# A change to a kernel

A Trainium2 kernel in raw Bass. Each change is traced through the code before it is run; then its result is given, and at the end why.

## The inputs

From the reference program:

~~~python
kernel_name = 'mk_hybrid_d1_jaxref_r8_64bb93'
~~~

The reference program's inputs, by name, type and shape:

~~~text
L0_attn_a_x: float32 [8, 512, 128]
L0_attn_a_Wq: float32 [128, 128]
L0_attn_a_Wk: float32 [128, 128]
L0_attn_a_Wv: float32 [128, 128]
L0_attn_a_Wb: float32 [16, 128]
L0_attn_a_Wo: float32 [128, 128]
L0_attn_a_conv_q: float32 [128, 4]
L0_attn_a_conv_k: float32 [128, 4]
L0_attn_a_conv_v: float32 [128, 4]
L0_attn_a_o_norm_w: float32 [8]
L0_attn_b_Wq: float32 [128, 128]
L0_attn_b_Wk: float32 [128, 128]
L0_attn_b_Wv: float32 [128, 128]
L0_attn_b_Wo: float32 [128, 128]
L0_attn_b_bo: float32 [128]
L0_ffn_Wg: float32 [128, 8]
L0_ffn_W1: float32 [8, 128, 256]
L0_ffn_W2: float32 [8, 256, 128]
~~~

## The kernel

This version passes the check below. Parts that the changes do not touch are left out, as marked.

~~~python
from contextlib import ExitStack
import concourse.bass as bass
from concourse import mybir
F32 = mybir.dt.float32
F32R = mybir.dt.float32r
ALU = mybir.AluOpType
ACT = mybir.ActivationFunctionType
AX_X = mybir.AxisListType.X
B, L, D = 8, 512, 128
H, HD = 16, 8
KC = 4
E, FF = 8, 256
EV = E // 2
CH = 64
NCH = L // CH
NT = B * CH
J = NT // 128
# ... lines 18 to 22 left out
HV = HD + 1
# ... lines 24 to 26 left out
def due(count):
    return not isinstance(count, int) or count > 0
# ... lines 29 to 35 left out
def build(nc, d, out):
    with ExitStack() as ctx:
        def sb(name, shape, dtype=F32):
            return ctx.enter_context(nc.sbuf_tensor(name, shape, dtype))
        def sem(name):
            return ctx.enter_context(nc.semaphore(name))
# ... lines 42 to 47 left out
        wqkv = sb("wqkv", [128, 3, D])
        wtap_h = sb("wtap_h", [128, 3 * KC + 1, D], F32R)
        wtap_l = sb("wtap_l", [128, 3 * KC + 1, D], F32R)
        wo_a = sb("wo_a", [128, D])
        onorm = sb("onorm", [128, 1])
        wo_n = sb("wo_n", [128, D])
        wqk_b = sb("wqk_b", [128, 2, D])
        wv_b = sb("wv_b", [128, 2, NP * HD])
        wo_b = sb("wo_b", [128, D])
        bo_row = sb("bo_row", [1, D])
        ones_row = sb("ones_row", [1, 128])
        wg = sb("wg", [128, E])
        w1_h = sb("w1_h", [128, E, FF], F32R)
        w1_l = sb("w1_l", [128, E, FF], F32R)
        w2 = sb("w2", [128, E, FC, D])
        eps_ln = sb("eps_ln", [128, 1])
        eps_on = sb("eps_on", [128, 1])
        eps_l2 = sb("eps_l2", [128, 1])
        neg_l2 = sb("neg_l2", [128, 1])
        one_col = sb("one_col", [128, 1])
        x_in = sb("x_in", [128, J, D])
        bn6 = sb("bn6", [128, J, 6])
        mv = sb("mv", [128, J, 2])
# ... lines 71 to 82 stand in the diff
        beta_p = sb("beta_p", [128, CH])
        q_p = sb("q_p", [128, HD, CH])
        k_p = sb("k_p", [128, HD, CH])
        wv = sb("wv", [128, 2 * HD, CH])
        kk = sb("kk", [128, HD, PAIRS, NB])
        kdot = sb("kdot", [128, PAIRS, NB])
        wv_part = sb("wv_part", [128, 2 * HD, BS - 1, NB])
        nw = sb("nw", [128, HD, CH])
        prod_mem = sb("prod_mem", [128, CH * HD * HV])
        prod = prod_mem[:].rearrange("p (t m e) -> p t m e", t=CH, m=HD)
        wtap = prod_mem[:, 0:(3 * KC + 1) * D].rearrange("p (k f) -> p k f", f=D)
# ... lines 94 to 108 left out
        x_r = sb("x_r", [128, J, D])
        bn6f = sb("bn6f", [128, J, 6])
        mvf = sb("mvf", [128, J, 2])
        rstdf = sb("rstdf", [128, J])
        xf = sb("xf", [128, J, D])
# ... lines 114 to 130 left out
        x2 = sb("x2", [128, J, D])
        x_odd = sb("x_odd", [128, J, D])
        y_odd = sb("y_odd", [128, J, D])
        y_even = sb("y_even", [128, J, D])
        x_b = sb("x_b", [128, J, D])
        x_keep = x_in
# ... lines 137 to 141 left out
        att_size, ktok_size, state_size = 2 * NP * 2 * CH, B * D, B * H * HV
# ... lines 143 to 149 left out
        lin_at = [slice(oq_size + NT * k, oq_size + NT * (k + 1)) for k in range(3)]
        lin = oq_mem[:, lin_at[0]].rearrange("p (j d) -> p j d", j=J)
        linT = oq_mem[:, lin_at[1]]
        x3 = oq_mem[:, lin_at[2]].rearrange("p (j d) -> p j d", j=J)
        bank = ctx.enter_context(nc.psum_tensor("bank", [128, 8, 512], F32))
        TB, QB, KB, MB, XB, ZB, YB = 0, 1, 2, 3, 4, 5, 7
        s_qkv = nc.dram_tensor("s_qkv", [NCH, 3, B, D, CH], F32, kind="Internal").ap()
        s_beta = nc.dram_tensor("s_beta", [NCH, B, H, CH], F32, kind="Internal").ap()
        s_o = nc.dram_tensor("s_o", [B, H, HD, CH], F32, kind="Internal").ap()
        s_x = nc.dram_tensor("s_x", [NCH, 128, J * D], F32, kind="Internal").ap()
        go, w_loaded, taps_ready = sem("go"), sem("w_loaded"), sem("taps_ready")
# ... lines 161 to 168 stand in the diff
        projected, sig_exp, sig_log = sem("projected"), sem("sig_exp"), sem("sig_log")
        sig_ready, beta_exp, beta_log = sem("sig_ready"), sem("beta_exp"), sem("beta_log")
        beta_ready, silu_ready = sem("beta_ready"), sem("silu_ready")
        squared, norms, norm_max = sem("squared"), sem("norms"), sem("norm_max")
        norm_log, norm_ready, qk_ready = sem("norm_log"), sem("norm_ready"), sem("qk_ready")
        qkv_stored, kv_loaded, q_loaded = sem("qkv_stored"), sem("kv_loaded"), sem("q_loaded")
        pre, kdot_ready = sem("pre"), sem("kdot_ready")
        taken, step, o_part = sem("taken"), sem("step"), sem("o_part")
        qk_ready_p, qdot_signed, qdot_ready = sem("qk_ready_p"), sem("qdot_signed"), sem("qdot_ready")
        oq_cleared, o_summed = sem("oq_cleared"), sem("o_summed")
        o_stored, o_loaded = sem("o_stored"), sem("o_loaded")
# ... lines 180 to 182 left out
        xr_ready, bnf_done, mvf_ready = sem("xr_ready"), sem("bnf_done"), sem("mvf_ready")
        rstdf_log, rstdf_ready, xf_ready = sem("rstdf_log"), sem("rstdf_ready"), sem("xf_ready")
# ... lines 185 to 216 left out
        def _(sp):
            def load_x(c):
                taken = held(sp, J * c)
                sp.wait_ge(go, 1)
                if due(taken):
                    sp.wait_ge(xn_ready, taken)
                sp.dma_start(x_in[:].rearrange("p j d -> p (j d)"), d["x"][c]).then_inc(x_loaded, 16)
            def pairs_out(c):
# ... lines 225 to 227 left out
                sp.wait_ge(silu_ready, three)
# ... lines 229 to 252 left out
            def heads_out(c):
# ... lines 254 to 268 left out
                sp.dma_start(x_r[:].rearrange("p j d -> p (j d)"), d["x"][c]).then_inc(xr_loaded, 16)
# ... lines 270 to 274 left out
            def load_mid(c):
# ... lines 276 to 280 left out
                sp.dma_start(x_b[:].rearrange("p j d -> p (j d)"), s_x[c]).then_inc(xb_loaded, 16)
# ... lines 282 to 287 left out
            for dst, src in WEIGHTS[:PREP_W]:
                sp.dma_start(dst, src).then_inc(prep_loaded, 16)
            load_x(1)
            for dst, src in WEIGHTS[PREP_W:]:
                sp.dma_start(dst, src).then_inc(w_loaded, 16)
# ... lines 293 to 339 left out
        def _(pool):
# ... lines 341 to 343 left out
            nc.gpsimd.memset(eps_ln[:], LN_EPS).then_inc(pool_ready, 1)
# ... lines 345 to 381 left out
            def delta_queries(c):
                pool.wait_ge(q_loaded, 16 * (c + 1))
                pool.wait_ge(taken, TAKES * (c + 1))
                tt(qk[:, :, 0], q_step[:, :, 0], kp_step[:, :, 0], ALU.mult).then_inc(qk_ready_p, 1)
                tt(qk[:, :, 1:3], bc(q_step[:, :, 1], 2, 2), kp_step[:, :, 2:4], ALU.mult).then_inc(qk_ready_p, 1)
                tt(qk[:, :, 3], q_step[:, :, 2], kp_step[:, :, 3], ALU.mult).then_inc(qk_ready_p, 1)
# ... lines 388 to 407 left out
                    tt(oq[:, :, j, :, HD], u[:, n, k], bc(qdot[:, k, n], 2, HD), ALU.mult).then_inc(o_part, 1)
                pool.wait_ge(o_part, at + 2)
                tt(oq[:, :, 1, :, HD], later[:, 0], later[:, 1], ALU.add).then_inc(o_part, 1)
            def moe_add(n, e):
                pool.wait_ge(odd_scaled, EV * n + e // 2 + 1)
                if e > 3:
                    pool.wait_ge(odd_added, EV * n + e // 2 - 1)
                tt(x_odd[:], x_odd[:], y_odd[:], ALU.add).then_inc(odd_added, 1)
            def moe_finish(n):
                moe_add(n, E - 1)
                pool.wait_ge(odd_added, EV * n + EV - 1)
# ... lines 419 to 428 stand in the diff
                    moe_add(i - 2, 3)
                delta_outputs(i, 1)
                if moe:
                    moe_add(i - 2, 5)
                    moe_finish(i - 2)
                delta_outputs(i, 2)
            delta_keys(0)
            delta_solve(0)
            pool.wait_ge(w1_split, 2)
            for g in range(2):
                column = oq_mem[:, oq_size * g:oq_size * (g + 1)].rearrange("p (n j m d) -> p n j m d", j=BS, m=HD, d=HD + 1)
                nc.gpsimd.memset(column[:, :, BS - 1, :, HD], 0.0).then_inc(oq_cleared, 1)
            step1(0, moe=False)
            step1(1, moe=False)
            with pool.Fori(2, NCH - 1) as i:
                step1(i)
            step1(NCH - 1, ahead=False)
            with pool.Fori(NCH - 2, 2 * NCH) as n:
                moe_add(n, 3)
                moe_add(n, 5)
# ... lines 449 to 472 stand in the diff
                    act.wait_ge(projected, 4 * c)
                if not first:
                    for x in (xnT_h, xnT_l):
                        nc.scalar.copy(x[:, :, 0:KC - 1], x[:, :, CH:CH + KC - 1]).then_inc(halo_kept, 1)
                    act.wait_ge(halo_kept, 2 * c)
                nc.scalar.copy(xnT_h[:, :, KC - 1:], bank[:, TB, :].rearrange("p (b t) -> p b t", b=B)
                               ).then_inc(xnT_ready, 1)
            def prep_sigmoid(c, z):
                src = bank[:, (QB, KB, QB)[z], :]
                act.wait_ge(projected, 4 * c + z + 1)
                nc.scalar.activation(sig[:, z], src, ACT.Exp, scale=-1.0).then_inc(sig_exp, 1)
                act.wait_ge(sig_exp, 3 * c + z + 1)
                nc.scalar.activation(sig[:, z], sig[:, z], ACT.Ln, bias=one_col[:]).then_inc(sig_log, 1)
                act.wait_ge(sig_log, 3 * c + z + 1)
                nc.scalar.activation(sig[:, z], sig[:, z], ACT.Exp, scale=-1.0).then_inc(sig_ready, 1)
            def prep_beta(c):
# ... lines 489 to 491 left out
                nc.scalar.activation(beta_T[:], bank[0:H, KB, :], ACT.Exp, scale=-1.0).then_inc(beta_exp, 1)
                act.wait_ge(beta_exp, c + 1)
                nc.scalar.activation(beta_T[:], beta_T[:], ACT.Ln, bias=one_col[0:H]).then_inc(beta_log, 1)
                act.wait_ge(beta_log, c + 1)
                nc.scalar.activation(beta_T[:], beta_T[:], ACT.Exp, scale=-1.0).then_inc(beta_ready, 1)
            def prep_square(c):
                act.wait_ge(silu_ready, 3 * c + 2)
                nc.scalar.activation(sq, qkv[:, 0:2], ACT.Square).then_inc(squared, 1)
            def prep_norm(c):
                act.wait_ge(norms, c + 1)
                nc.scalar.activation(rqk[:], bank[:, QB:QB + 2, :], ACT.Relu, bias=neg_l2[:]).then_inc(norm_max, 1)
                act.wait_ge(norm_max, c + 1)
                nc.scalar.activation(rqk[:], rqk[:], ACT.Ln, bias=eps_l2[:]).then_inc(norm_log, 1)
                act.wait_ge(norm_log, c + 1)
                nc.scalar.activation(rqk[:], rqk[:], ACT.Exp, scale=-0.5).then_inc(norm_ready, 1)
            def out_square(c):
                act.wait_ge(o_loaded, 16 * (c + 1))
                nc.scalar.activation(osq[:], o_T[:], ACT.Square).then_inc(o_squared, 1)
            def out_norm(c):
                act.wait_ge(o_norms, c + 1)
# ... lines 512 to 519 stand in the diff
            def moe_xfT(n):
                act.wait_ge(xf_transposed, n + 1)
                if due(n):
                    act.wait_ge(xT_rest, n)
                nc.scalar.copy(xfT[:], bank[:, MB, :]).then_inc(xfT_ready, 1)
            def moe_exp(n):
                act.wait_ge(lsub_ready, n + 1)
                nc.scalar.activation(pexp[:].rearrange("p j e -> p (j e)"), lsub[:].rearrange("p j e -> p (j e)"),
                                     ACT.Exp).then_inc(pexp_ready, 1)
            def moe_split(n):
                act.wait_ge(xfT_ready, n + 1)
                if due(FC * E * n):
                    act.wait_ge(z_ready, FC * E * n)
                nc.scalar.copy(xT_h[:], xfT[:]).then_inc(xT_ready, 1)
            def moe_expert(n, e):
                if due(E * n + e - 1):
                    act.wait_ge(y_part, E * n + e - 1)
                for f in range(FC):
# ... lines 538 to 553 stand in the diff
                    act.wait_ge(gate_taken, n + 1)
                if e % 2 == 0:
                    if due(EV * n + e // 2):
                        act.wait_ge(added, EV * n + e // 2)
                elif e == 1:
                    if due(n):
                        act.wait_ge(x2_stored, 16 * n)
                elif e > 3:
                    act.wait_ge(odd_added, EV * n + e // 2 - 1)
                for j in range(J):
                    last = nc.scalar.activation((x_odd if e == 1 else y_odd if e % 2 else y_even)[:, j],
                                                bank[:, (XB, YB)[e % 2], 128 * j:128 * j + 128], ACT.Copy,
                                                scale=gate_now[:, j, e:e + 1])
                last.then_inc((even_scaled, odd_scaled)[e % 2], 1)
            def step1(i, prep=True, out=True, moe=True):
                c, o, n = i + 2, i - 1, i - 2
                if moe:
                    moe_expert(n, 0)
                    moe_exp(n)
# ... lines 573 to 579 stand in the diff
                    moe_scale(n, 1)
                if prep:
                    prep_xnT(c)
                if out:
                    out_square(o)
                if moe:
                    moe_expert(n, 3)
                    moe_scale(n, 2)
                if prep:
                    prep_sigmoid(c, 0)
                if out:
                    out_norm(o)
                if moe:
                    moe_expert(n, 4)
                    moe_scale(n, 3)
                if prep:
                    prep_sigmoid(c, 1)
                if moe:
# ... lines 598 to 604 stand in the diff
                if prep:
                    prep_sigmoid(c, 2)
                if out:
                    moe_xfT(o)
                if moe:
                    moe_scale(n, 5)
                if prep:
                    prep_beta(c)
                    prep_square(c)
                if moe:
                    moe_expert(n, 7)
                if out:
                    moe_split(o)
                if moe:
                    moe_scale(n, 6)
                if prep:
                    prep_norm(c)
                if moe:
                    moe_scale(n, 7)
            def lin_xT(c):
                act.wait_ge(xn_transposed, NCH + c + 1)
# ... lines 626 to 628 left out
            def lin_exp(c):
                act.wait_ge(phi_low, c + 1)
                nc.scalar.activation(phi_min[:], phi_min[:], ACT.Exp).then_inc(phi_exp, 1)
# ... lines 632 to 642 left out
                    if half == 0:
                        if due(c):
                            act.wait_ge(state_parts, c)
                    nc.scalar.copy(k_tok[:, 4 * half:4 * half + 4], bank[:, (MB, TB)[half], :].rearrange(
                        "p (b f) -> p b f", b=4)).then_inc(ktok_ready, 1)
            def lin_outT(c):
                act.wait_ge(lin_transposed, c + 1)
                nc.scalar.copy(linT, bank[:, MB, :]).then_inc(linT_ready, 1)
            nc.scalar.preload_act_table_set("natural_log_exp_and_others")
            act.wait_ge(go, 1)
            act.wait_ge(pool_ready, POOL_ALL)
# ... lines 654 to 664 stand in the diff
            prep_beta(0)
            prep_square(0)
            prep_xnT(1)
            prep_norm(0)
            for z in range(3):
                prep_sigmoid(1, z)
            prep_beta(1)
            prep_square(1)
            act.wait_ge(w_loaded, 16 * (len(WEIGHTS) - PREP_W))
            nc.scalar.copy(w1_h[:], w1).then_inc(w1_split, 1)
            prep_norm(1)
            step1(0, out=False, moe=False)
            step1(1, moe=False)
            step1(2)
            with act.Fori(3, NCH - 2) as i:
                step1(i)
            for i in range(NCH - 2, NCH):
# ... lines 682 to 690 stand in the diff
                moe_scale(n, 0)
                moe_expert(n, 2)
                moe_scale(n, 1)
# ... lines 694 to 700 stand in the diff
                if lin:
                    lin_outT(i)
# ... lines 703 to 709 stand in the diff
                    lin_xT(i + 1)
                moe_scale(n, 6)
                if lin:
                    moe_xfT(n + 1)
                    moe_split(n + 1)
                if pre:
# ... lines 716 to 727 stand in the diff
            moe_expert(n, 3)
            lin_xT(0)
            moe_scale(n, 2)
            moe_expert(n, 4)
            moe_scale(n, 3)
            lin_exp(0)
            moe_expert(n, 5)
            moe_scale(n, 4)
            out_square(o)
            moe_expert(n, 6)
            out_norm(o)
# ... lines 739 to 747 stand in the diff
            step2(0)
            with act.Fori(1, NCH - 1) as i:
                step2(i)
            step2(NCH - 1, pre=False)
            step2(NCH, lin=False, pre=False)
        @block.tensor
        def _(pe):
            def prep_transpose(c):
                pe.wait_ge(xn_ready, J * (c + 1))
                if due(c):
                    pe.wait_ge(xnT_ready, c)
                for j in range(J):
                    last = nc.tensor.transpose(bank[:, TB, 128 * j:128 * j + 128], xn[:, j], ident[:])
                last.then_inc(xn_transposed, 1)
# ... lines 762 to 767 left out
            def prep_project(c, z):
# ... lines 769 to 774 left out
                else:
                    pe.wait_ge(silu_ready, 3 * c + 1)
                split_matmul(bank[:, (QB, KB, QB)[z], :],
                             [(KC * z + k, slice(k, k + CH)) for k in range(KC)]).then_inc(projected, 1)
            def prep_beta(c):
                pe.wait_ge(silu_ready, 3 * c + 2)
                split_matmul(bank[:, KB, :], [(3 * KC, slice(KC - 1, KC - 1 + CH))]).then_inc(projected, 1)
            def prep_norms(c):
                pe.wait_ge(squared, c + 1)
                pe.wait_ge(silu_ready, 3 * c + 3)
# ... lines 785 to 801 left out
            def moe_transpose(n):
                pe.wait_ge(xf_ready, J * (n + 1))
                for j in range(J):
                    last = nc.tensor.transpose(bank[:, MB, 128 * j:128 * j + 128], xf[:, j], ident[:])
# ... lines 806 to 837 left out
            def moe_expert(n, e):
                moe_up(n, e)
                if e >= 1:
                    moe_down(n, e - 1)
            def step1(i, prep=True, out=True, moe=True):
                c, o, n = i + 2, i - 1, i - 2
                for e in range(3):
                    if moe:
                        moe_expert(n, e)
                if prep:
                    prep_transpose(c)
                if moe:
                    moe_expert(n, 3)
# ... lines 851 to 854 left out
                if moe:
                    moe_expert(n, 4)
# ... lines 857 to 860 left out
                if moe:
                    moe_expert(n, 5)
                if prep:
                    prep_project(c, 2)
                if moe:
                    moe_expert(n, 6)
# ... lines 867 to 870 left out
                if moe:
                    moe_expert(n, 7)
# ... lines 873 to 988 left out
            def step2(i, lin=True, pre=True):
# ... lines 990 to 997 left out
                moe_expert(n, 2)
# ... lines 999 to 1001 left out
                moe_expert(n, 3)
# ... lines 1003 to 1006 left out
                moe_expert(n, 4)
# ... lines 1008 to 1031 left out
            for e in range(3):
                moe_expert(n, e)
            lin_pre(0)
            moe_expert(n, 3)
            lin_project(0)
            for e in range(4, 6):
                moe_expert(n, e)
            out_norms(o)
            moe_expert(n, 6)
            out_project(o)
            moe_expert(n, 7)
            moe_down(n, E - 1)
            moe_transpose(o)
            moe_route(o)
            step2(0)
            with pe.Fori(1, NCH - 1) as i:
                step2(i)
            step2(NCH - 1, pre=False)
            step2(NCH, lin=False, pre=False)
        @block.vector
# ... lines 1052 to 1077 stand in the diff
                   xnT_h[:, :, KC - 1:].bitcast(F32), ALU.subtract).then_inc(xnT_rest, 1)
            def prep_silu(c, z):
                dve.wait_ge(sig_ready, 3 * c + z + 1)
                if z == 0:
                    if due(16 * 4 * c):
                        dve.wait_ge(qkv_stored, 16 * 4 * c)
                tt(qkv[:, z], bank[:, (QB, KB, QB)[z], :], sig[:, z], ALU.mult).then_inc(silu_ready, 1)
            def prep_qk(c):
                dve.wait_ge(norm_ready, c + 1)
                stt(qkv[:, 0], qkv[:, 0], QSCALE, rqk[:, 0], ALU.mult, ALU.mult).then_inc(qk_ready, 1)
                tt(qkv[:, 1], qkv[:, 1], rqk[:, 1], ALU.mult).then_inc(qk_ready, 1)
# ... lines 1089 to 1120 left out
            def delta_kdot(c):
                dve.wait_ge(pre, PRE_OPS * c + BS)
                red(kdot[:], kk[:].rearrange("p d k n -> p k n d"), AX_X, ALU.add).then_inc(kdot_ready, 1)
# ... lines 1124 to 1130 left out
            def delta_sum(c, g):
                first, end = O_GROUPS[g]
                dve.wait_ge(o_part, GROUP_OPS * (NG * c + g + 1))
                dve.wait_ge(oq_cleared, 2)
                if g == 0:
                    if due(c):
                        dve.wait_ge(o_stored, 16 * c)
                red(o_p[:, :, BS * first:BS * end].rearrange("p m t -> p t m"),
                    oq_mem[:, oq_size * (g % 2):oq_size * (g % 2) + (end - first) * BS * HD * (HD + 1)].rearrange(
                        "p (t m d) -> p t m d", m=HD, d=HD + 1), AX_X, ALU.add).then_inc(o_summed, 1)
            def out_on(c):
                dve.wait_ge(o_rnorm, c + 1)
                tt(on[:], o_T[:], orn[:], ALU.mult).then_inc(on_ready, 1)
            def out_residual(c):
# ... lines 1145 to 1156 stand in the diff
                    if due(n):
                        dve.wait_ge(xf_transposed, n)
                normed(xf, src, mvf, rstdf, j, xf_ready)
            def moe_logits(n):
                dve.wait_ge(routed, n + 1)
                lp = bank[:, MB, 0:J * E].rearrange("p (j e) -> p j e", j=J)
                nc.vector.tensor_copy(logit[:], lp).then_inc(route, 1)
                red(lmax[:], lp, AX_X, ALU.max).then_inc(route, 1)
            def moe_above(n):
                dve.wait_ge(route, 9 * n + 2)
                tt(lsub[:], logit[:], bc(lmax[:], 2, E), ALU.subtract).then_inc(lsub_ready, 1)
# ... lines 1168 to 1215 left out
            def moe_add(n, e, src=x2):
                dve.wait_ge(even_scaled, EV * n + e // 2 + 1)
                if e:
                    dve.wait_ge(added, EV * n + e // 2)
                elif due(EV * n):
                    dve.wait_ge(odd_added, EV * n)
                tt(x2[:], y_even[:], src if src is x3 else src[:], ALU.add).then_inc(added, 1)
            dve.wait_ge(prep_loaded, 16 * PREP_W)
            tt(wtap[:, 0:3 * KC].rearrange("p (z k) f -> p z k f", k=KC), bc(wqkv[:], 2, KC),
               wtap[:, 0:3 * KC].rearrange("p (z k) f -> p z k f", k=KC), ALU.mult).then_inc(taps_scaled, 1)
            dve.wait_ge(pool_ready, POOL_ALL)
            dve.wait_ge(taps_split, 1)
            tt(wtap_l[:], wtap, wtap_h[:].bitcast(F32), ALU.subtract).then_inc(taps_split, 1)
# ... lines 1229 to 1239 stand in the diff
                    elif blk == 15 and gap == 3:
                        prep_qk(c)
                if moe:
                    if blk == 0:
                        if gap == 0:
                            moe_level(n)
                        elif gap == 1:
                            moe_ranks(n)
                        elif gap == 2:
                            moe_pick(n)
                        else:
                            moe_pick_sum(n)
                    elif blk == 1:
                        if gap == 0:
                            moe_pick_inverse(n)
                        elif gap == 1:
                            moe_weights(n)
                        elif gap == 2:
                            moe_take(n)
                    elif (blk, gap) in ((3, 0), (8, 0), (12, 1), (15, 0)):
                        e = 2 * (3, 8, 12, 15).index(blk)
                        moe_add(n, e, x2 if e else x_r)
                if ahead and blk == 5 and gap == 0:
                    delta_kdot(i + 1)
                if blk == 6 and gap == 0:
                    delta_qdot(i)
                elif blk == 6 and gap == 1:
# ... lines 1267 to 1287 stand in the diff
                        if gap == 1:
                            moe_logits(o)
                        elif gap == 2:
                            moe_above(o)
                        elif gap == 3:
                            moe_ties(o)
            def step1(i, prep=True, out=True, moe=True, ahead=True, first=False):
                delta_take(i, first)
                for blk in range(NB):
                    delta_products(i, blk, first)
                    between(i, blk, 0, prep, out, moe, ahead)
                    delta_u(i, blk)
                    between(i, blk, 1, prep, out, moe, ahead)
                    delta_outer(i, blk)
# ... lines 1302 to 1324 stand in the diff
            step1(1, moe=False)
            step1(2)
            with dve.Fori(3, NCH - 2) as i:
                step1(i)
            step1(NCH - 2, prep=False)
# ... lines 1330 to 1336 stand in the diff
                    dve.wait_ge(xn_transposed, NCH + c)
                for j in range(J):
                    normed(xn, x_b, mv, rstd, j, xn_ready)
            def lin_phi_low(c):
                dve.wait_ge(qk_projected, c + 1)
                ts(phi_min[:], bank[:, QB:QB + 2, :], 0.0, None, ALU.min).then_inc(phi_low, 1)
            def lin_phi(c):
                dve.wait_ge(phi_exp, c + 1)
                for r in range(2):
                    stt(phi_k[:, :, r], bank[:, KB, :].rearrange("p (b t) -> p b t", b=B), 0.0,
                        phi_min[:, 1].rearrange("p (b t) -> p b t", b=B), ALU.max, ALU.add).then_inc(phi_ready, 1)
# ... lines 1348 to 1359 left out
            def lin_out(c, j):
                dve.wait_ge(numer, J * c + j + 1)
                src = bank[:, (TB, MB)[j % 2], 0:H * HV].rearrange("p (h e) -> p h e", h=H)
                ts(den[:, j], src[:, :, HD], LIN_EPS, None, ALU.add).then_inc(den_ready, 1)
# ... lines 1364 to 1366 left out
                tt(lin[:, j].rearrange("p (h e) -> p h e", h=H), src[:, :, 0:HD], bc(rden[:, j], 2, HD), ALU.mult
# ... lines 1368 to 1370 left out
                for k in range(3):
                    nb = min(3, B - 3 * k)
                    tt(dstate[:, 3 * k:3 * k + nb].rearrange("p b h e -> p b (h e)"),
                       bank[:, k, 0:nb * H * HV].rearrange("p (b f) -> p b f", b=nb),
                       bc(state_mask[:].rearrange("p h e -> p (h e)"), 1, nb), ALU.mult).then_inc(state_masked, 1)
                dve.wait_ge(state_masked, 3 * (c + 1))
                tt(state[:], state[:], dstate, ALU.add).then_inc(state_ready, 1)
            def lin_residual(c):
                dve.wait_ge(lin_projected, c + 1)
                dve.wait_ge(kept, c + 1)
                if due(c):
# ... lines 1382 to 1388 stand in the diff
                nc.vector.tensor_copy(x_keep[:], x_b[:]).then_inc(kept, 1)
            def step2(i, lin=True, pre=True, src=x3):
                n = NCH + i - 1
                moe_take(n)
                if lin:
                    lin_att(i, 0)
                moe_add(n, 0, src)
                if lin:
                    lin_att(i, 1)
                    lin_out(i, 0)
                if lin:
# ... lines 1400 to 1417 left out
                if lin:
                    for j in range(J):
                        moe_xn(n + 1, x3, j)
                moe_add(n, 6)
                if lin:
                    moe_split(n + 1)
                if pre:
                    lin_phi_low(i + 1)
                if lin:
                    moe_rank(n + 1)
                if pre:
                    lin_phi(i + 1)
                if lin:
                    moe_gate(n + 1)
            o, n = NCH - 1, NCH - 2
            moe_level(n)
            moe_ranks(n)
            moe_gate(n)
            moe_take(n)
            lin_pre(0)
# ... lines 1438 to 1443 stand in the diff
            lin_phi(0)
            moe_add(n, 4)
# ... lines 1446 to 1454 stand in the diff
            step2(0, src=x_r)
            with dve.Fori(1, NCH - 1) as i:
                step2(i)
            step2(NCH - 1, pre=False)
            step2(NCH, lin=False, pre=False)
def kernel(**inputs):
    import numpy as np
    import concourse.bacc as bacc
    from concourse.bass_utils import run_bass_kernel_spmd
    def a(name):
        return np.asarray(inputs["L0_" + name])
    f = np.float32
    def rows(x):
        x = x.reshape(J, 2, NCH, CH, D).transpose(2, 1, 3, 0, 4)
        return np.ascontiguousarray(x.reshape(NCH, 128, J * D))
    p = np.arange(128)
    convs = np.stack([a("attn_a_conv_q").T, a("attn_a_conv_k").T, a("attn_a_conv_v").T])
    arrays = {
        "x": rows(a("attn_a_x")),
        "wqkv": np.stack([a("attn_a_Wq").T, a("attn_a_Wk").T, a("attn_a_Wv").T], axis=1),
        "conv": np.broadcast_to(convs[None], (128, 3, KC, D)).reshape(128, 3 * KC, D),
        "wbeta": np.pad(a("attn_a_Wb").T, ((0, 0), (0, D - H))),
# ... lines 1477 to 1479 left out
        "wv_b": a("attn_b_Wv").T.reshape(D, NP, 2, HD).transpose(0, 2, 1, 3).reshape(D, 2, NP * HD),
# ... lines 1481 to 1484 left out
        "w2": a("ffn_W2").reshape(E, FC, 128, D).transpose(2, 0, 1, 3),
# ... lines 1486 to 1496 left out
    out = nc.dram_tensor("out_x", (NCH, 128, J * D), F32, kind="ExternalOutput").ap()
    build(nc, d, out)
    r = run_bass_kernel_spmd(nc, [{"in_" + k: v for k, v in arrays.items()}], core_ids=[0])
    y = r.results[0]["out_x"].reshape(NCH, 2, CH, J, D).transpose(3, 1, 0, 2, 4)
    return np.ascontiguousarray(y.reshape(B, L, D))
~~~

## The check

Each version is built for the chip and then run in the instruction-level simulator with its race detector on. The run must end, and the outputs must be finite and agree with the reference within bounds. A version can fail by a data race, a semaphore race, a deadlock, NaN or inf, wrong values, a read of memory that it has not written, or a refusal by the build. The simulator fills memory that was never written with NaN and refuses most reads of bytes that still belong to an earlier tile.

## Change 1, to the kernel above

~~~diff
--- before.py
+++ after.py
@@ -71,12 +71,15 @@
         rstd = sb("rstd", [128, J])
         xn = sb("xn", [128, J, D])
         neg_mean = sb("neg_mean", [128, J])
+        square_sum = sb("square_sum", [128, J])
         neg_meanf = sb("neg_meanf", [128, J])
+        square_sumf = sb("square_sumf", [128, J])
         xnT_h = sb("xnT_h", [128, B, KC - 1 + CH], F32R)
         xnT_l = sb("xnT_l", [128, B, KC - 1 + CH], F32R)
         sig = sb("sig", [128, 3, NT])
         qkv = sb("qkv", [128, 3, NT])
         beta_T = sb("beta_T", [H, NT])
+        squares = sig[:, 2].rearrange("p (j d) -> p j d", j=J)
         sq = sig[:, 0:2]
         rqk = sb("rqk", [128, 2, NT])
         pin = sb("pin", [128, 2, HD, CH])
@@ -161,8 +164,8 @@
         pool_ready = sem("pool_ready")
         x_loaded, bn_done, mv_ready = sem("x_loaded"), sem("bn_done"), sem("mv_ready")
         rstd_log, rstd_ready, xn_ready = sem("rstd_log"), sem("rstd_ready"), sem("xn_ready")
-        mean_negated, xn_centred = sem("mean_negated"), sem("xn_centred")
-        meanf_negated, xf_centred = sem("meanf_negated"), sem("xf_centred")
+        mean_ready, xn_centred, xn_squared = sem("mean_ready"), sem("xn_centred"), sem("xn_squared")
+        meanf_ready, xf_centred, xf_squared = sem("meanf_ready"), sem("xf_centred"), sem("xf_squared")
         xn_transposed, xnT_ready, halo_kept = sem("xn_transposed"), sem("xnT_ready"), sem("halo_kept")
         xnT_rest, taps_scaled, prep_loaded = sem("xnT_rest"), sem("taps_scaled"), sem("prep_loaded")
         taps_split, w1_split = sem("taps_split"), sem("w1_split")
@@ -419,10 +422,9 @@
                 pool.wait_ge(added, EV * (n + 1))
                 tt(x_odd[:], x_odd[:], x2[:], ALU.add).then_inc(odd_added, 1)
             def step1(i, ahead=True, moe=True):
+                delta_queries(i)
                 if ahead:
                     delta_keys(i + 1)
-                delta_queries(i)
-                if ahead:
                     delta_solve(i + 1)
                 delta_outputs(i, 0)
                 if moe:
@@ -449,24 +451,36 @@
                 moe_finish(n)
         @block.scalar
         def _(act):
-            def prep_rstd(c):
+            def norm_rows(src, dst, neg_mean, square_sum, rstd, c, mean_ready, centred, squared, log, ready, done):
+                for j in range(J):
+                    nc.scalar.activation(dst[:, j], src[:, j], ACT.Copy, scale=-1.0 / D, accum_out=neg_mean[:, j:j + 1]
+                                         ).then_inc(mean_ready, 1)
+                for j in range(J):
+                    act.wait_ge(mean_ready, J * c + j + 1)
+                    nc.scalar.activation(dst[:, j], src[:, j], ACT.Identity, bias=neg_mean[:, j:j + 1]).then_inc(centred, 1)
+                for j in range(J):
+                    act.wait_ge(centred, J * c + j + 1)
+                    nc.scalar.activation(squares[:, j], dst[:, j], ACT.Square, accum_out=square_sum[:, j:j + 1]
+                                         ).then_inc(squared, 1)
+                act.wait_ge(squared, J * (c + 1))
+                nc.scalar.activation(rstd[:], square_sum[:], ACT.Ln, bias=eps_ln[:], scale=1.0 / D).then_inc(log, 1)
+                act.wait_ge(log, c + 1)
+                nc.scalar.activation(rstd[:], rstd[:], ACT.Exp, scale=-0.5).then_inc(ready, 1)
+                act.wait_ge(ready, c + 1)
+                for j in range(J):
+                    nc.scalar.activation(dst[:, j], dst[:, j], ACT.Copy, scale=rstd[:, j:j + 1]).then_inc(done, 1)
+            def prep_xn(c):
+                act.wait_ge(x_loaded, 16 * (c + 1))
+                if due(c):
+                    act.wait_ge(xn_transposed, c)
+                    act.wait_ge(silu_ready, 3 * c)
+                norm_rows(x_in, xn, neg_mean, square_sum, rstd, c, mean_ready, xn_centred, xn_squared, rstd_log, rstd_ready,
+                          xn_ready)
+            def lin_rstd(c):
                 act.wait_ge(mv_ready, J * (c + 1))
                 nc.scalar.activation(rstd[:], mv[:, :, 1], ACT.Ln, bias=eps_ln[:]).then_inc(rstd_log, 1)
-                act.wait_ge(rstd_log, c + 1)
+                act.wait_ge(rstd_log, NCH + c + 1)
                 nc.scalar.activation(rstd[:], rstd[:], ACT.Exp, scale=-0.5).then_inc(rstd_ready, 1)
-            def prep_xn(c):
-                if due(J * c):
-                    act.wait_ge(xn_ready, J * c)
-                if due(c):
-                    act.wait_ge(xn_transposed, c)
-                nc.scalar.activation(neg_mean[:], mv[:, :, 0], ACT.Copy, scale=-1.0).then_inc(mean_negated, 1)
-                act.wait_ge(mean_negated, c + 1)
-                for j in range(J):
-                    nc.scalar.activation(xn[:, j], x_in[:, j], ACT.Identity, bias=neg_mean[:, j:j + 1]).then_inc(xn_centred, 1)
-                act.wait_ge(rstd_ready, c + 1)
-                for j in range(J):
-                    act.wait_ge(xn_centred, J * c + j + 1)
-                    nc.scalar.activation(xn[:, j], xn[:, j], ACT.Copy, scale=rstd[:, j:j + 1]).then_inc(xn_ready, 1)
             def prep_xnT(c, first=False):
                 act.wait_ge(xn_transposed, c + 1)
                 if due(4 * c):
@@ -512,8 +526,8 @@
                 nc.scalar.activation(orn[:], bank[:, MB, :], ACT.Ln, bias=eps_on[:], scale=1.0 / HD).then_inc(o_log, 1)
                 act.wait_ge(o_log, c + 1)
                 nc.scalar.activation(orn[:], orn[:], ACT.Exp, scale=-0.5).then_inc(o_rnorm, 1)
-            def moe_rstd(n):
-                act.wait_ge(mvf_ready, J * (n + 1))
+            def lin_rstdf(n):
+                act.wait_ge(mvf_ready, J * (n - NCH + 1))
                 nc.scalar.activation(rstdf[:], mvf[:, :, 1], ACT.Ln, bias=eps_ln[:]).then_inc(rstdf_log, 1)
                 act.wait_ge(rstdf_log, n + 1)
                 nc.scalar.activation(rstdf[:], rstdf[:], ACT.Exp, scale=-0.5).then_inc(rstdf_ready, 1)
@@ -538,16 +552,11 @@
                     act.wait_ge(z_ready, FC * (E * n + e) + f + 1)
                     nc.scalar.activation(hid[:, e % 2, f], bank[:, ZB + f, :], ACT.Relu).then_inc(hid_ready, 1)
             def moe_xf(n):
+                act.wait_ge(xr_ready, n + 1)
                 if due(n):
                     act.wait_ge(xf_transposed, n)
-                nc.scalar.activation(neg_meanf[:], mvf[:, :, 0], ACT.Copy, scale=-1.0).then_inc(meanf_negated, 1)
-                act.wait_ge(meanf_negated, n + 1)
-                for j in range(J):
-                    nc.scalar.activation(xf[:, j], x_r[:, j], ACT.Identity, bias=neg_meanf[:, j:j + 1]).then_inc(xf_centred, 1)
-                act.wait_ge(rstdf_ready, n + 1)
-                for j in range(J):
-                    act.wait_ge(xf_centred, J * n + j + 1)
-                    nc.scalar.activation(xf[:, j], xf[:, j], ACT.Copy, scale=rstdf[:, j:j + 1]).then_inc(xf_ready, 1)
+                norm_rows(x_r, xf, neg_meanf, square_sumf, rstdf, n, meanf_ready, xf_centred, xf_squared, rstdf_log,
+                          rstdf_ready, xf_ready)
             def moe_scale(n, e):
                 act.wait_ge(y_part, E * n + e + 1)
                 if e == 0:
@@ -573,7 +582,6 @@
                     moe_expert(n, 1)
                     moe_expert(n, 2)
                 if prep:
-                    prep_rstd(c)
                     prep_xn(c)
                 if moe:
                     moe_scale(n, 0)
@@ -598,7 +606,6 @@
                     moe_expert(n, 5)
                     moe_scale(n, 4)
                 if out:
-                    moe_rstd(o)
                     moe_xf(o)
                 if moe:
                     moe_expert(n, 6)
@@ -654,11 +661,9 @@
             act.wait_ge(prep_loaded, 16 * PREP_W)
             act.wait_ge(taps_scaled, 1)
             nc.scalar.copy(wtap_h[:], wtap).then_inc(taps_split, 1)
-            prep_rstd(0)
             prep_xn(0)
             prep_xnT(0, first=True)
             prep_sigmoid(0, 0)
-            prep_rstd(1)
             prep_xn(1)
             for z in range(1, 3):
                 prep_sigmoid(0, z)
@@ -682,9 +687,10 @@
                 step1(i, prep=False)
             def step2(i, lin=True, pre=True):
                 n = NCH + i - 1
+                moe_expert(n, 0)
+                moe_scale(n - 1, 7)
                 if lin:
                     lin_v(i)
-                moe_expert(n, 0)
                 moe_expert(n, 1)
                 if lin:
                     lin_ktok(i)
@@ -694,7 +700,7 @@
                 moe_expert(n, 3)
                 moe_scale(n, 2)
                 if pre:
-                    prep_rstd(NCH + i + 1)
+                    lin_rstd(i + 1)
                 moe_expert(n, 4)
                 moe_scale(n, 3)
                 moe_expert(n, 5)
@@ -703,7 +709,7 @@
                 moe_scale(n, 4)
                 moe_expert(n, 6)
                 if lin:
-                    moe_rstd(n + 1)
+                    lin_rstdf(n + 1)
                 moe_scale(n, 5)
                 moe_expert(n, 7)
                 if pre:
@@ -716,12 +722,13 @@
                     lin_exp(i + 1)
                 if lin:
                     moe_exp(n + 1)
-                moe_scale(n, 7)
+                else:
+                    moe_scale(n, 7)
             o, n = NCH - 1, NCH - 2
             moe_expert(n, 0)
             moe_exp(n)
             moe_expert(n, 1)
-            prep_rstd(NCH)
+            lin_rstd(0)
             moe_expert(n, 2)
             moe_scale(n, 0)
             moe_scale(n, 1)
@@ -739,9 +746,7 @@
             moe_scale(n, 5)
             moe_expert(n, 7)
             moe_scale(n, 6)
-            moe_rstd(o)
             moe_xf(o)
-            moe_scale(n, 7)
             moe_xfT(o)
             moe_split(o)
             moe_exp(o)
@@ -1052,26 +1057,16 @@
         def _(dve):
             tt, ts, stt, red = (nc.vector.tensor_tensor, nc.vector.tensor_scalar, nc.vector.scalar_tensor_tensor,
                                 nc.vector.tensor_reduce)
-            def stats_tile(src, b6, j, bn_done):
-                nc.vector.bn_stats(b6[:, j], src[:, j]).then_inc(bn_done, 1)
-            def stats_sum(b6, out_mv, bn_done, mv_ready, c):
+            def stats(src, b6, out_mv, bn_done, mv_ready, c):
+                for j in range(J):
+                    nc.vector.bn_stats(b6[:, j], src[:, j]).then_inc(bn_done, 1)
                 done = held(dve, J * (c + 1))
                 dve.wait_ge(go, 1)
                 dve.wait_ge(bn_done, done)
                 for j in range(J):
                     nc.vector.bn_aggr(out_mv[:, j], b6[:, j]).then_inc(mv_ready, 1)
-            def stats(src, b6, out_mv, bn_done, mv_ready, c):
-                for j in range(J):
-                    stats_tile(src, b6, j, bn_done)
-                stats_sum(b6, out_mv, bn_done, mv_ready, c)
             def normed(dst, src, mvt, r, j, done):
                 ts(dst[:, j], src[:, j], mvt[:, j, 0:1], r[:, j:j + 1], ALU.subtract, ALU.mult).then_inc(done, 1)
-            def prep_stats_tile(c, j):
-                if j == 0:
-                    dve.wait_ge(x_loaded, 16 * (c + 1))
-                stats_tile(x_in, bn6, j, bn_done)
-            def prep_stats_sum(c):
-                stats_sum(bn6, mv, bn_done, mv_ready, c)
             def prep_xnT_rest(c):
                 dve.wait_ge(xnT_ready, c + 1)
                 tt(xnT_l[:, :, KC - 1:], bank[:, TB, :].rearrange("p (b t) -> p b t", b=B),
@@ -1145,12 +1140,6 @@
                 dve.wait_ge(o_projected, c + 1)
                 dve.wait_ge(xr_loaded, 16 * (c + 1))
                 tt(x_r[:], x_r[:], bank[:, MB, :].rearrange("p (j d) -> p j d", j=J), ALU.add).then_inc(xr_ready, 1)
-            def out_stats_tile(c, j):
-                if j == 0:
-                    dve.wait_ge(xr_ready, c + 1)
-                stats_tile(x_r, bn6f, j, bnf_done)
-            def out_stats_sum(c):
-                stats_sum(bn6f, mvf, bnf_done, mvf_ready, c)
             def moe_xn(n, src, j):
                 if j == 0:
                     dve.wait_ge(rstdf_ready, n + 1)
@@ -1229,11 +1218,7 @@
             def between(i, blk, gap, prep, out, moe, ahead):
                 c, o, n = i + 2, i - 1, i - 2
                 if prep:
-                    if blk == 0:
-                        prep_stats_tile(c, gap)
-                    elif blk == 1 and gap == 0:
-                        prep_stats_sum(c)
-                    elif blk == 4 and gap == 0:
+                    if blk == 3 and gap == 2:
                         prep_xnT_rest(c)
                     elif (blk, gap) in ((6, 2), (9, 3), (12, 3)):
                         prep_silu(c, (6, 9, 12).index(blk))
@@ -1267,21 +1252,15 @@
                     delta_qdot_sign(i)
                 elif blk == 13 and gap == 1:
                     delta_sum(i, 0)
-                elif blk == 14 and gap == 2:
-                    delta_sum(i, 1)
                 if out:
-                    if blk == 2 and gap == 0:
+                    if blk == 1 and gap == 3:
+                        delta_sum(o, 1)
+                    elif blk == 2 and gap == 0:
                         delta_sum(o, 2)
                     elif blk == 7 and gap == 2:
                         out_on(o)
                     elif blk == 9 and gap == 0:
                         out_residual(o)
-                    elif blk == 9:
-                        out_stats_tile(o, gap - 1)
-                    elif blk == 10 and gap == 0:
-                        out_stats_tile(o, J - 1)
-                    elif blk == 10 and gap == 1:
-                        out_stats_sum(o)
                     elif blk == 14 and gap == 0:
                         moe_split(o)
                     elif blk == 15:
@@ -1302,23 +1281,18 @@
                     between(i, blk, 2, prep, out, moe, ahead)
                     delta_state(i, blk)
                     between(i, blk, 3, prep, out, moe, ahead)
-            def prep_stats(c):
-                for j in range(J):
-                    prep_stats_tile(c, j)
-                prep_stats_sum(c)
-            prep_stats(0)
             prep_xnT_rest(0)
-            prep_stats(1)
             for z in range(3):
                 prep_silu(0, z)
             prep_xnT_rest(1)
             prep_qk(0)
-            for z in range(3):
+            for z in range(2):
                 prep_silu(1, z)
+            delta_kdot(0)
+            prep_silu(1, 2)
             dve.wait_ge(w1_split, 1)
             tt(w1_l[:], w1, w1_h[:].bitcast(F32), ALU.subtract).then_inc(w1_split, 1)
             ts(wo_n[:], wo_a[:], onorm[:], None, ALU.mult).then_inc(taps_ready, 1)
-            delta_kdot(0)
             prep_qk(1)
             dve.wait_ge(taps_split, 2)
             step1(0, out=False, moe=False, first=True)
@@ -1330,7 +1304,7 @@
             step1(NCH - 1, prep=False, ahead=False)
             def lin_pre(c):
                 dve.wait_ge(xb_loaded, 16 * (c + 1))
-                stats(x_b, bn6, mv, bn_done, mv_ready, NCH + c)
+                stats(x_b, bn6, mv, bn_done, mv_ready, c)
             def lin_xn(c):
                 dve.wait_ge(rstd_ready, NCH + c + 1)
                 if due(NCH + c):
@@ -1382,7 +1356,7 @@
                     dve.wait_ge(added, EV * (NCH + c - 1) + 1)
                 tt(x3, x_keep[:], bank[:, MB, :].rearrange("p (j d) -> p j d", j=J), ALU.add).then_inc(x3_ready, 1)
                 dve.wait_ge(x3_ready, c + 1)
-                stats(x3, bn6f, mvf, bnf_done, mvf_ready, NCH + c)
+                stats(x3, bn6f, mvf, bnf_done, mvf_ready, c)
             def lin_keep(c):
                 if due(c):
                     dve.wait_ge(x3_ready, c)
@@ -1438,6 +1412,7 @@
             lin_xn(0)
             lin_keep(0)
             moe_add(n, 0, x_r)
+            delta_sum(o, 1)
             delta_sum(o, 2)
             moe_add(n, 2)
             lin_phi_low(0)
@@ -1446,9 +1421,6 @@
             out_on(o)
             moe_add(n, 6)
             out_residual(o)
-            for j in range(J):
-                out_stats_tile(o, j)
-            out_stats_sum(o)
             moe_split(o)
             moe_rank(o)
             moe_gate(o)
~~~

### Trace

1. The hunks, in order.
- SBUF: adds `square_sum` and `square_sumf` [128, J], plus the alias `squares` = `sig[:, 2]`. J = 8*64/128 = 4.
- Semaphores: `mean_ready`, `xn_squared`, `meanf_ready`, `xf_squared` come in; `mean_negated`, `meanf_negated` go out.
- Pool `step1`: `delta_queries(i)` moves ahead of `delta_keys(i + 1)`.
- Scalar: `norm_rows` is new; `prep_xn` is rewritten on it with a new wait on `silu_ready`; `prep_rstd` becomes `lin_rstd`.
- Scalar: `moe_rstd` becomes `lin_rstdf`; `moe_xf` uses `norm_rows` and waits `xr_ready`.
- Scalar `step1` and the prologue lose the `prep_rstd`/`moe_rstd` calls.
- Scalar `step2` and the bridge: `moe_scale(n, 7)` is deferred to the next trip, after `moe_expert(n, 0)`.
- Vector: the phase-1 statistics go; `prep_xnT_rest` moves to block 3 gap 2; `delta_sum(·, 1)` moves into the following step; prologue `delta_kdot(0)` moves before `prep_silu(1, 2)`; `lin_pre` and `lin_residual` pass `c` in place of `NCH + c` to `stats`.

2. New storage and operands. The two new tensors hold only 32 bytes of data per partition, so no sum is needed. `squares` is NT = 512 fp32 viewed as [128, 4, 128], which matches `dst[:, j]`. `accum_out` targets are [128, 1] SBUF columns, and the Trainium skill's ScalarE page says ACTIVATE can give an accumulator output summed along the free dimension. `Copy` with `scale=-1.0 / D` therefore gives minus the mean. `Square` accumulates the sum of squares, and `Ln` with `scale=1.0 / D` and `bias=eps_ln[:]` followed by `Exp` at -0.5 is the reciprocal deviation. The arithmetic closes.

3. `norm_rows` for c = 0, ordering. Four `Copy` instructions raise `mean_ready` to 4; each `Identity` waits `J * c + j + 1`, i.e. 1..4, before it reads the column and rewrites `dst[:, j]`. `Square` waits `centred` 1..4. `Ln` waits `squared` 4, `Exp` waits `log` 1, and the final copies wait `ready` 1. Each read of a just-written column has a wait, so same-engine visibility is covered. The constant `eps_ln` is covered by `act.wait_ge(pool_ready, POOL_ALL)` before the prologue.

4. Is `x_in` reloaded too early? `load_x` waits on `xn_ready`; the last `xn_ready` increments follow `ready`, which follows `squared`, which follows all `centred` reads of `x_in`. That closes the write-after-read.

5. Who else owns `sig[:, 2]`? `prep_silu(c, 2)` on VectorE reads it, and `prep_sigmoid(c, 2)` on ScalarE writes it. Before overwriting it, the new `prep_xn` waits:
`if due(c): act.wait_ge(xn_transposed, c); act.wait_ge(silu_ready, 3 * c)`.
For chunk c this demands that all three SiLU products of chunks 0..c-1 are finished. This is a protective wait; the question is whether every call site issues the work that meets it first.

6. Call site in the loop: `step1(i)` calls `prep_xn(i + 2)`, needing `silu_ready` >= 3*(i + 2). For i = 0 that is 6: chunks 0 and 1. The prologue issues `prep_sigmoid` for both chunks before `step1(0)`, and VectorE issues `prep_silu(1, 2)` in its own prologue. In the last trip, i = 5, the need is 21, with chunk 6's sigmoids issued in step 4. Closed for the loop.

7. Call site in the prologue. After the change ScalarE issues, in this order:
`prep_xn(0)`, `prep_xnT(0, first=True)`, `prep_sigmoid(0, 0)`, `prep_xn(1)`, `for z in range(1, 3): prep_sigmoid(0, z)`.
For `prep_xn(1)`, `due(1)` is `not isinstance(1, int) or 1 > 0`, which is true. The instruction stream then holds `act.wait_ge(silu_ready, 3)`.
What has raised `silu_ready` by then? The incrementer is `tt(qkv[:, z], ...).then_inc(silu_ready, 1)` in `prep_silu(c, z)`, one per call, behind `dve.wait_ge(sig_ready, 3 * c + z + 1)`. `sig_ready` rises once per `prep_sigmoid`. With only `prep_sigmoid(0, 0)` issued, `sig_ready` = 1, so `prep_silu(0, 0)` runs and `silu_ready` = 1. VectorE next waits `sig_ready` >= 2 for z = 1.
`prep_sigmoid(0, 1)` and `prep_sigmoid(0, 2)` stand after `prep_xn(1)` on the same ScalarE queue, which the skill's PSUM page calls strict FIFO. ScalarE stays at `silu_ready` >= 3 with the value 1, and VectorE at `sig_ready` >= 2 with the value 1. That is a cycle.

8. Could another increment lift `silu_ready` to 3? The other printed users count three per chunk, among them these: the PE `prep_beta` waits `3 * c + 2` and `prep_norms` waits `3 * c + 3`; ScalarE `prep_square` waits `3 * c + 2`. A hidden increment would spoil these counts, and the name appears in no other printed `then_inc`. The cycle stands. The other wait, `xn_transposed` >= 1, is met, since PE's transpose of chunk 0 was already needed by `prep_xnT(0)`.

9. Does anything earlier fail? Before that wait only `prep_xn(0)`, `prep_xnT(0)` and one sigmoid run on ScalarE. Step 3 cleared the first. `prep_xnT(0)` waits `xn_transposed` 1, fed by PE waiting `xn_ready` 4. VectorE starts with `prep_xnT_rest(0)`, behind `xnT_ready` 1. No race among these is visible.

10. Remaining places, briefly. `moe_xf(o)` also writes `squares`; in `step1` it stands before `prep_sigmoid(c, 2)` and after `prep_xn(c)`'s wait, so it is ordered. With `prep=False`, the earlier `prep_norm` waits `norms`, which PE raises after waiting `silu_ready` `3 * c + 3`. That closes too.

11. Phase-2 counts: `lin_rstd(c)` waits `mv_ready` J*(c+1), matching `stats(..., c)`, and `rstd_log` NCH+c+1, one per chunk. `lin_rstdf(NCH + i)` waits `mvf_ready` J*(i+1). Both agree.

12. Deferred `moe_scale(n - 1, 7)` reads `gate_now` while VectorE's `moe_take(n)` may rewrite it; the body of `moe_take` is left out, so this stays open. The buffer handover for the moved `delta_sum(o, 1)` depends likewise on the left-out waits of `delta_outputs` and `heads_out`. Prologue `delta_kdot(0)` follows `prep_qk(0)`, so its inputs can arrive. All of these lie later than step 7.

13. Weighing. The wait added to protect `sig[:, 2]` is right in the loop but unsatisfiable at the prologue's `prep_xn(1)`, because two of the three sigmoids it depends on come after it on its own queue. This happens on every schedule and before any main-loop step. The forecast is a deadlock in the prologue, ScalarE waiting on `silu_ready` and VectorE on `sig_ready`.

Verdict before the run: it deadlocks (chance of passing: 2 in 100).

### Result

The version deadlocked.

~~~text
DeadlockException: Deadlock detected!
simulate(): machine quiescent with 34 timeline(s) still parked — deadlock:
  core 0 I-2781: parked on SemWait { wait: SyncWait { sync_type: semaphore, id: 131, ant_name: Some("silu_ready"), wait_mode: sem_ge_imm, wait_value: Some(2), wait_reg: None }, receive_overhead_ns: 29 }
  core 0 I-493: parked on SemWait { wait: SyncWait { sync_type: semaphore, id: 139, ant_name: Some("kv_loaded"), wait_mode: sem_ge_imm, wait_value: Some(48), wait_reg: None }, receive_overhead_ns: 35 }
  core 0 I-5315: parked on SemWait { wait: SyncWait { sync_type: semaphore, id: 127, ant_name: Some("sig_ready"), wait_mode: sem_ge_imm, wait_value: Some(2), wait_reg: None }, receive_overhead_ns: 7 }
[cut]
~~~

## Trying a fix

Step 7 found this cycle. I-5315 is VectorE's `prep_silu(0, 1)` at `sig_ready` >= 2; I-2781 at `silu_ready` >= 2 is likely PE's `prep_beta(0)`. I-493 awaits `kv_loaded` 48 downstream; ScalarE's wait for 3 is presumably cut. The repair must issue both remaining chunk 0 sigmoids before `prep_xn(1)`, keeping its guard on `squares`.

~~~diff
--- before.py
+++ after.py
@@ -665,7 +665,7 @@
             prep_xnT(0, first=True)
             prep_sigmoid(0, 0)
-            prep_xn(1)
             for z in range(1, 3):
                 prep_sigmoid(0, z)
+            prep_xn(1)
             prep_beta(0)
             prep_square(0)
~~~

With all three sigmoids issued, VectorE can raise `silu_ready` to 3, and only then does `prep_xn(1)` overwrite `squares`. Counts and space stay unchanged. PE parked at `silu_ready` >= 2 rather than on `xn_ready` suggests that `prep_transpose(1)` does not block the chunk 0 projections. The remaining risk is a hidden second fault: the deferred `moe_scale(n - 1, 7)` against `moe_take(n)`, or the moved `delta_sum(o, 1)`, whose partners are left out. A pass is more likely than not. Chance of passing: 73 in 100.

The patched version failed with a data race.

~~~text
RaceCondition: Single-core race (core 0)
WRITE(oq_mem) without proper synchronization with prior op READ(oq_mem) which is DVE instruction #801, but this WRITE is only synchronized with DVE instructions through #798.
Prior Instruction I-6785 : DVE TensorReduce wait:S[oq_cleared]>=2 out=[dt.float32@o_p_set+24:[[512, 128], [1, 24], [64, 8]]] in=[dt.float32@oq_mem_set+1728:[[3456, 128], [9, 192], [1, 9]]] op=AluOpType.add axis=AxisListType.X  update:S[o_summed]++1
Current Instruction I-2074 : ACT TensorCopy wait:S[xn_transposed]>=9 out=[dt.float32@oq_mem_set+2240:[[3456, 128], [1, 512]]] in=[dt.float32@bank_set:[[4096, 128], [1, 512]]]  update:S[xnT_ready]++1
~~~

### A second try, on top of the first

The first fault is gone; a race that it hid now shows. The read at `oq_mem_set+1728` covers 1728 to 3455, the second half: the bridge's `delta_sum(o, 1)`. The write of 512 at 2240, behind `xn_transposed` >= 9, is likely `lin_xT(0)`, since `lin_at[1]` starts at 1728 + 512. Its chain runs back to the last `xn_ready` of `lin_xn(0)`, DVE #798. After that VectorE issues `lin_keep(0)`, `moe_add(n, 0, x_r)` and this sum: #799, #800, #801. The change's line `delta_sum(o, 1)` there, replacing the sum in block 14 of the last step, set it off. The sum must precede `lin_xn(0)`, so that the existing chain covers it. Group 2 reads at most offsets 0 to 1727, away from all `lin_at` slices, and may stay.

~~~diff
--- before.py
+++ after.py
@@ -1410,8 +1410,8 @@
             moe_take(n)
             lin_pre(0)
+            delta_sum(o, 1)
             lin_xn(0)
             lin_keep(0)
             moe_add(n, 0, x_r)
-            delta_sum(o, 1)
             delta_sum(o, 2)
             moe_add(n, 2)
~~~

The reduction now precedes the four `xn_ready` increments on the VectorE queue, so the wait for `xn_transposed` 9 covers it. Its own inputs come from Pool's last `delta_outputs(i, 1)`, which should need no VectorE bridge work, as the older placement in block 14 was earlier still. Order and totals of `o_summed` stay. What could still fail is phase 2: the deferred `moe_scale(n - 1, 7)` reads `gate_now`, and the guard in `moe_take(n)` is left out. Chance of passing: 75 in 100.

The patched version passed the check.

The run confirms both moves together; the patched version was not run on a chip. The first cures the cycle, the second the race on `oq_mem`. "The sum must precede `lin_xn(0)`" is too strong: a wait on `o_summed` before the write of `lin_xT(0)` would also order it. The "must" of the first try is too strong as well: where `prep_xn(1)` stood, `prep_sigmoid(0, 2)` had not been issued, so `sig[:, 2]` held nothing that VectorE still had to read, and the wait on `silu_ready` could have been left out at that one call. Given up are `prep_xn(1)` ahead of the last two sigmoids of chunk 0 and `lin_xn(0)` ahead of the sum. PE's order and Pool's inputs were partly guessed from left-out lines.

## Why change 1 failed

The first rule comes from the code's counts and from the Trainium skill's PSUM page, which calls the ScalarE queue strict FIFO: an instruction whose work a wait needs, directly or through another engine, cannot stand behind that wait on the same queue. Before the change `prep_xn` had no wait on `silu_ready` and did not touch `sig[:, 2]`. The cycle consists of ordinary semaphore waits, so a chip would hang too (not run).

The second rule is that a wait on a count orders only what precedes the increments it counts. A VectorE read issued after those increments needs some other wait that covers it before another engine overwrites its bytes. Before the change the group 1 sum of the last step stood in block 14, ahead of `lin_xn(0)` on the VectorE queue, so the `xn_ready` chain covered it.

The trace in hindsight. Step 7 decided the first run and holds. Step 9 is false where it says "only `prep_xn(0)`, `prep_xnT(0)` and one sigmoid run on ScalarE" and "VectorE starts with `prep_xnT_rest(0)`". ScalarE first runs `nc.scalar.copy(wtap_h[:], wtap)`, and VectorE first scales `wtap` and computes `wtap_l`. Neither changes the finding.

Step 12 left the moved `delta_sum(o, 1)` open, but for the waits of `delta_outputs` and `heads_out`. It did not look at the bridge, where `lin_at` places phase 2 tensors in the same half of `oq_mem`. The first run stopped in the prologue and hid that race; the second run showed it. The deferred `moe_scale(n - 1, 7)` of step 12 stays in the patched version, which passed in the simulator; its guard rests on left-out lines.

To carry over. When a change adds a wait on another engine's count to a helper, check each prologue call as well as the loop: on a strictly ordered queue, every instruction that the awaited value needs, directly or through another engine, must be issued before the wait. When a change delays a read, check also what later reuses its bytes, and whether the wait there still covers the read.
